# Role-conditioned adapters with layer norms around an attention and MLP block

A Trainium2 kernel in raw Bass, and a series of changes to it. Each change is traced through the code, then its result is given.

The kernel sorts 32 batch rows by role into eight 128-token windows; six hold one role each, and windows 4 and 5 take two adapter passes each. Layers 0, 2 and 3 run a chain per window (load, down, GELU, up, normalise), while layer 1 and the two MLPs work on token halves, the MLPs in five phases of which the last two take a quarter of the tokens each. PE, the scalar and Vector engines and Pool walk the one list that `plan` returns and run the steps their own `do` tables name, while the sync engine runs its own program, so order between engines comes from semaphores alone. PE writes eight fixed PSUM banks and its `take` waits for the semaphore of a bank's last reader; Vector and scalar engines read the banks, Pool computes `rstd` and does indirect DMA, and the sync engine streams weights. Rotating buffers such as the four `yB` slots are freed by counted waits like `out_done`.

## The inputs

The reference program's inputs, by name, type and shape:

~~~text
x: float32 [32, 32, 256]
itok_B_1_2: int32 [32]
itok_B_17_1546: int32 [32]
_lenS: int32 [32]
L0_cond_W_down: float32 [3, 256, 128]
L0_cond_b_down: float32 [3, 128]
L0_cond_W_up: float32 [3, 128, 256]
L0_cond_b_up: float32 [3, 256]
L0_cond_gamma: float32 [3, 256]
L0_cond_beta: float32 [3, 256]
L1_cond_Wq: float32 [256, 256]
L1_cond_Wk: float32 [256, 256]
L1_cond_Wv: float32 [256, 256]
L1_cond_Wp: float32 [256, 256]
L1_cond_bp: float32 [256]
L1_cond_cW1: float32 [256, 1024]
L1_cond_cb1: float32 [1024]
L1_cond_cW2: float32 [1024, 256]
L1_cond_cb2: float32 [256]
L1_cond_mW1: float32 [512, 1024]
L1_cond_mb1: float32 [1024]
L1_cond_mW2: float32 [1024, 256]
L1_cond_mb2: float32 [256]
L2_cond_W_down: float32 [3, 256, 128]
L2_cond_b_down: float32 [3, 128]
L2_cond_W_up: float32 [3, 128, 256]
L2_cond_b_up: float32 [3, 256]
L2_cond_gamma: float32 [3, 256]
L2_cond_beta: float32 [3, 256]
L3_cond_W_down: float32 [3, 256, 128]
L3_cond_b_down: float32 [3, 128]
L3_cond_W_up: float32 [3, 128, 256]
L3_cond_b_up: float32 [3, 256]
L3_cond_ln_w: float32 [3, 256]
L3_cond_ln_b: float32 [3, 256]
~~~

## The kernel

This version passes the check below. Parts that the changes do not touch are left out, as marked.

~~~python
from contextlib import ExitStack
import concourse.bass as bass
from concourse import mybir
F32 = mybir.dt.float32
F32R = mybir.dt.float32r
I32 = mybir.dt.int32
U32 = mybir.dt.uint32
ALU = mybir.AluOpType
ACT = mybir.ActivationFunctionType
X_AXIS = mybir.AxisListType.X
P = 128
B, S, D = 32, 32, 256
N = B * S
R = 3
KD = D // P
HID = 4 * D
JT = HID // P
HALF = N // 2
G = HALF // P
WB = P // S
WIN = N // P
MESSY = (4, 5)
FULL = WIN - len(MESSY)
PASSES = FULL + 2 * len(MESSY)
ORDER = {0: (0, 1, 2, 3, 6, 7, 4, 5), 2: tuple(range(WIN)), 3: tuple(range(WIN))}
HALF_FULL = 4
LAST = (WIN - 2, WIN - 1)
LN_EPS = 1e-5
SCALE = float(D) ** -0.5
BD, GAMMA0, BETA0, GAMMA2, BETA2 = (0, 1, 2), 3, 5, 7, 9
PER_ROLE = 11
BP = PER_ROLE * R
CB1, CB2 = BP + KD, BP + KD + JT
MB1, MB2 = CB2 + KD, CB2 + KD + JT
ROWS = MB2 + KD
XSLOTS, YSLOTS, WSLOTS, TSLOTS = 3, 4, 4, 8
LOAD_BANKS = (2, 2, 1, 2, 1, 2, 1, 2)
PROJECT_BANKS, SCORE_BANKS = (0, 4), (2, 7)
PHASES = ((0, HALF), (HALF, HALF), (0, HALF), (HALF, HALF // 2), (HALF + HALF // 2, HALF // 2))
STAGE = 3
def full_column(c):
    return c if c < MESSY[0] else c - len(MESSY)
def row_column(c):
    return FULL + c - MESSY[0] if c in MESSY else full_column(c)
def role_columns(c):
    if c in MESSY:
        return [FULL + 2 * (c - MESSY[0]) + n for n in range(2)]
    return [full_column(c)]
def place_of(layer, c):
    return ORDER[layer].index(c)
def like_done(layer, c):
    return 1 + sum((d in MESSY) == (c in MESSY) for d in ORDER[layer][:place_of(layer, c)])
def passes_of(layer):
    return [(c, column) for c in ORDER[layer] for column in role_columns(c)]
def pass_of(layer, c):
    return [n for n, (d, _) in enumerate(passes_of(layer)) if d == c]
def plan():
    steps = [("order",), ("chunk_vecs",), ("fold_transpose", 0), ("fold_transpose", 1), ("vectors",), ("fold", 0, 0), ("load", 0, 0),
             ("fold", 0, 1), ("fold_low", 0)]
    first = (("up0", 1), ("center0", 2), ("down0", 0), ("load0", -1), ("turn0", 3))
    last_a = (("down2", 0), ("down3", 2), ("center2", 1), ("finish3", 3))
    last_b = (("load2", -1), ("up2", 0), ("turn2", 1), ("up3", 2), ("close3", 2))
    def tick0(t):
        for name, late in first:
            if 0 <= t - late < WIN:
                steps.append((name[:-1], 0, ORDER[0][t - late]))
    for t in range(7):
        tick0(t)
# ... lines 69 to 94 left out
    steps.extend([("outer", 1, 0), ("weights", 8)])
    for j in range(JT):
        steps.append(("hidden", 2, j))
        if j == 3:
            steps.append(("weights", 9))
    steps.extend([("outer", 2, 0)])
    starts = {0: 0, 1: 1, 2: 2, 3: 3, 4: 6, 5: 7}
    def half_tick(n):
        for name, late in (last_a, last_b)[n % 2]:
            for c, start in starts.items():
                if start == n // 2 - late:
                    steps.append((name[:-1], int(name[-1]), c))
    n = -1
    for phase in (3, 4):
        for unit in [("hidden", phase, j) for j in range(JT)] + [("outer", phase, q) for q in range(4)]:
            steps.append(unit)
            if unit != ("hidden", 3, 0):
                half_tick(n)
                n += 1
    while n < 2 * (starts[MESSY[1]] + 4):
        half_tick(n)
        n += 1
    for name, layer in (("load", 2), ("down", 2), ("up", 2), ("center", 2), ("turn", 2), ("down", 3)):
        for c in LAST:
            steps.append((name, layer, c))
    for name, c in (("up", 0), ("close", 0), ("up", 1), ("finish", 0), ("close", 1), ("finish", 1)):
        steps.append((name, 3, LAST[c]))
    return steps
def build(nc, a, out):
    steps = plan()
    with ExitStack() as ctx:
        at = [(nc.sbuf_base + 31) // 32 * 32]
        def place(name, shape, dt, offset=None):
# ... lines 128 to 135 left out
        def sem(name):
            return ctx.enter_context(nc.semaphore(name))
        bank = [ctx.enter_context(nc.psum_tensor(f"bank{b}", [P, 512], F32)) for b in range(8)]
# ... lines 139 to 342 left out
        zB_rest = sem("zB_rest")
        downB_ps = sem("downB_ps")
        upB_ps = sem("upB_ps")
        varB_ready = sem("varB_ready")
        rstdB_ready = sem("rstdB_ready")
        out_ready = sem("out_ready")
        last_done = sem("last_done")
        values_ps = sem("values_ps")
        values_ready = sem("values_ready")
        x1_split = sem("x1_split")
        project_ps = sem("project_ps")
        y_ready = sem("y_ready")
        scores_ps = sem("scores_ps")
# ... lines 356 to 370 left out
        def lane_a(layer, c):
            return place_of(layer, c) + (WIN if layer else 0)
        def pass_a(layer, c):
            return [n + (PASSES if layer else 0) for n in pass_of(layer, c)]
        def like_a(layer, c):
            return like_done(layer, c) + ((len(MESSY) if c in MESSY else FULL) if layer else 0)
        def chain_bank(layer, c):
            if layer == 0:
                return 4 + place_of(0, c) % 3
            if layer == 2:
                return 4 + c % 2
            return 6 + c % 2 if c < 6 else 2 + c % 2
        def turn_bank(layer, c):
            return 7 if layer == 0 else chain_bank(2, c)
        def ring_bank(phase, j):
            return 2 + j % (3 if phase < 3 else 2)
        def x1_done(c):
            return (x1_rest, like_done(0, c)) if c in MESSY else (x1_window, KD * like_done(0, c))
        def zB_done(c):
            return (zB_rest, like_done(2, c)) if c in MESSY else (zB_ready, like_done(2, c))
        def first_final(c):
            return 1 + sum((c + 1) * P > tok for tok, _ in PHASES[3:])
        def half_of(phase):
            lo, width = PHASES[phase]
            return lo // HALF, slice(lo % HALF, lo % HALF + width)
        def rows(w, t):
            return a[w][t * P:(t + 1) * P, :]
        def four_tiles(w, t):
            return a[w][t * 4 * P:(t + 1) * 4 * P, :].rearrange("(k p) n -> p k n", p=P)
        def wide(slot):
            return stage[slot][:, :]
        def tiled(slot):
            return stage[slot][:, :].rearrange("p (k n) -> p k n", n=D)
# ... lines 404 to 408 left out
        for t in range(2 * KD):
            pieces.append((rows("L1_cond_mW1", t), wide, [w[:, t, :] for w in mw1]))
        for t in range(2):
            pieces.append((four_tiles("L1_cond_mW2", t), tiled, [w[:, 4 * t:4 * t + 4, :] for w in mw2]))
        def filling(p):
            return (p + 2) % STAGE, (p + 2) // STAGE + 1
        def load_row(eng, c, j):
            return eng.value_load(from_row_i[S * j:S * j + 1, row_column(c):row_column(c) + 1], min_val=0, max_val=N - S)
        def store(eng, c, j, row):
            eng.dma_start(out.rearrange("b s d -> (b s) d")[bass.ds(row, S), :],
                          yB[c % YSLOTS][S * j:S * (j + 1), :]).then_inc(last_done, 16)
        down_w = {0: "L0_cond_W_down", 2: "L2_cond_W_down", 3: "L3_cond_W_down"}
        up_w = {0: "L0_cond_W_up", 2: "L2_cond_W_up", 3: "L3_cond_W_up"}
        block = ctx.enter_context(nc.Block())
        @block.sync
        def _(sp):
            sp.dma_start(roles_i[:, :], a["itok_B_1_2"].partition_broadcast(P)).then_inc(ids_in, 16)
            sp.dma_start(role_col_i[:, 0:1], a["itok_B_1_2"].rearrange("(b o) -> b o", o=1)).then_inc(ids_in, 16)
            sp.dma_start(role_col_i[:, 1:2], a["itok_B_17_1546"].rearrange("(b o) -> b o", o=1)).then_inc(ids_in, 16)
            for n, pair in enumerate((("L1_cond_Wq", "L1_cond_Wk"), ("L1_cond_Wv", "L1_cond_Wp"))):
                for m, w in enumerate(pair):
                    sp.dma_start(tiled(n)[:, KD * m:KD * (m + 1), :],
                                 a[w].rearrange("(k p) n -> p k n", p=P)).then_inc(stage_in[n], 16)
            def piece(p):
                slot, _ = filling(p)
                src, view, _ = pieces[p]
                if p == 1:
                    sp.wait_ge(wT_ps, 2)
                elif p == 2:
                    sp.wait_ge(fold_ps, KD)
                elif p > 2:
                    sp.wait_ge(w_ready, p - STAGE + 1)
                sp.dma_start(view(slot), src).then_inc(stage_in[slot], 16)
            role = {}
            def load_role(column):
                role[column] = sp.value_load(chunk_role_i[0:1, column:column + 1], min_val=0, max_val=R - 1)
            def adapter_weights(layer, n):
                c, column = passes_of(layer)[n]
                if layer == 3:
                    slot, down, up, done = n % WSLOTS, wdB, wuB, wB_in
                    if n >= WSLOTS:
                        sp.wait_ge(upB_ps, place_of(3, passes_of(3)[n - WSLOTS][0]) + 1)
                else:
                    i = n + (PASSES if layer else 0)
                    slot, down, up, done = i % WSLOTS, wdA, wuA, wA_in
                    if i >= WSLOTS:
                        user, m = (0, i - WSLOTS) if i - WSLOTS < PASSES else (2, i - WSLOTS - PASSES)
                        sp.wait_ge(upA_ps, lane_a(user, passes_of(user)[m][0]) + 1)
                r = role[column]
                sp.dma_start(down[slot][:, :, :],
                             a[down_w[layer]].rearrange("r (k p) n -> r p k n", p=P)[bass.ds(r, 1), :, :, :]
                             .rearrange("r p k n -> (r p) k n")).then_inc(done[slot], 16)
                sp.dma_start(up[slot][:, :],
                             a[up_w[layer]][bass.ds(r, 1), :, :].rearrange("r p n -> (r p) n")).then_inc(done[slot], 16)
            sp.wait_ge(constants, 2)
            for m, w in enumerate(("L0_cond_b_up", "L2_cond_b_up", "L3_cond_b_up")):
                sp.dma_start(bu_rows[0:2 * R, m, :],
                             a[w].unsqueeze(0).to_broadcast([2, R, D])).then_inc(bu_late_in if m else bu_in, 16)
            piece(0)
            sp.wait_ge(chunks_ready, 1)
            for n in range(PASSES):
                if n == FULL:
                    sp.wait_ge(rest_roles_ready, 1)
                load_role(passes_of(0)[n][1])
                adapter_weights(0, n)
                if n == 7:
                    piece(1)
            for name, w in (("gamma3", "L3_cond_ln_w"), ("beta3", "L3_cond_ln_b")):
                sp.dma_start(table[name][:, :, :], a[w].partition_broadcast(P)).then_inc(tables_in, 16)
            piece(2)
            piece(3)
            for n in range(WSLOTS):
                adapter_weights(2, n)
                adapter_weights(3, n)
            for p in range(4, len(pieces)):
                piece(p)
            for n in range(WSLOTS, PASSES):
                adapter_weights(2, n)
                adapter_weights(3, n)
            sp.wait_ge(rows_in_ready, 1)
            row = {(c, j): load_row(sp, c, j) for c in LAST for j in range(0, 2)}
            for c in LAST:
                sp.wait_ge(out_ready, c + 1)
                for j in range(0, 2):
                    store(sp, c, j, row[c, j])
            sp.wait_ge(last_done, 16 * WB * len(LAST))
        @block.tensor
        def _(pe):
            read = [None] * 8
            def take(b, done, value):
                if read[b]:
                    pe.wait_ge(*read[b])
                read[b] = (done, value)
            def split_matmul(dst, w, x, first, last):
                pe.matmul(dst, w[0], x[0], start=first, stop=False)
                pe.matmul(dst, w[0], x[1], start=False, stop=False)
                return pe.matmul(dst, w[1], x[0], start=False, stop=last)
            def vectors():
                pe.wait_ge(constants, 2)
                pe.wait_ge(vectors_in, (3 + 4 * KD) * 16)
                pe.wait_ge(mlp_vectors_in, 5 * 16)
                take(0, vectors_ready, 1)
                pe.transpose(bank[0][:, 0:ROWS], vec_rows[:, :], ident[0:ROWS, 0:ROWS]).then_inc(vectors_ps, 1)
            def find_order():
                pe.wait_ge(sorts_ready, 1)
                take(1, rows_in_ready, 1)
                pe.matmul(bank[1][:, 0:FULL], seat[:, :], rows_of[:, :], start=True, stop=True).then_inc(order_ps, 1)
            def rest():
                pe.wait_ge(rest_sorts_ready, 1)
                pe.wait_ge(spread_ready, 1)
                take(0, rest_ready, 1)
                pe.matmul(bank[0][:, 0:4], seat2[:, :], rest_values[:, :], start=True, stop=True)
                pe.matmul(bank[0][:, 8:8 + 2 * WB], spread[:, 0, :], sorts[:, 16:24],
                          start=True, stop=True).then_inc(rest_ps, 1)
            def chunk_vectors():
                pe.wait_ge(role_hot_ready, 1)
                pe.wait_ge(vectors_in, (3 + 4 * KD) * 16)
                take(5, chunk_vecs_ready, 1)
                pe.matmul(bank[5][:, 0:PER_ROLE * FULL], vec_rows[0:PER_ROLE * R, :],
                          role_pick[:, :, :].rearrange("p v c -> p (v c)"), start=True, stop=True).then_inc(chunk_vecs_ps, 1)
# ... lines 529 to 533 left out
            def codes_sorted():
                pe.wait_ge(code_sorts_ready, 1)
                take(6, codes_ready, 1)
                pe.matmul(bank[6][:, 0:B], spread[:, 1, :], sorts[:, :], start=True, stop=True).then_inc(codes_ps, 1)
            def fold_transpose(part):
                pe.wait_ge(constants, 2)
                for n, (slot, half) in ((0, (0, 0)), (1, (0, 1))) if part == 0 else ((2, (1, 0)),):
                    pe.wait_ge(stage_in[slot], 32)
# ... lines 542 to 657 left out
            def hidden(phase, j):
                (h, cols), n = half_of(phase), phase * JT + j
                b = ring_bank(phase, j)
                take(b, g_high, n + 1)
                if phase < 2:
                    pe.wait_ge(w_ready, KD)
                    pe.wait_ge(ao_ready, KD * (h + 1))
                    w, x = cw1, [(ao[h], k) for k in range(KD)]
                else:
                    pe.wait_ge(w_ready, 8)
                    pe.wait_ge(cms_ready, KD * (h + 1))
                    w, x = mw1, [(ao[h], k) for k in range(KD)] + [(cms[h], k) for k in range(KD)]
                for k, (v, kk) in enumerate(x):
                    mm = split_matmul(bank[b][:, 0:PHASES[phase][1]], [u[:, k, j * P:(j + 1) * P] for u in w],
                                      [u[:, kk, cols] for u in v], k == 0, k == len(x) - 1)
                mm.then_inc(hidden_ps, 1)
# ... lines 674 to 695 left out
                  "hidden": hidden, "outer": outer}
            for name, *args in steps:
                if name in do:
                    do[name](*args)
        @block.scalar
        def _(act):
            for kind, w in enumerate(("L0_cond_b_down", "L2_cond_b_down", "L3_cond_b_down")):
                act.dma_start(vec_rows[R * kind:R * (kind + 1), :], a[w]).then_inc(vectors_in, 16)
            for v, w in ((GAMMA0, "L0_cond_gamma"), (BETA0, "L0_cond_beta"), (GAMMA2, "L2_cond_gamma"),
                         (BETA2, "L2_cond_beta")):
                for m in range(KD):
                    act.dma_start(vec_rows[R * (v + m):R * (v + m + 1), :],
                                  a[w][:, m * P:(m + 1) * P]).then_inc(vectors_in, 16)
            act.wait_ge(constants, 1)
            act.activation(gelu_first[:, :], part_col[:, :], ACT.Gelu)
            act.wait_ge(ids_in, 48)
            act.copy(spread[:, 0, :], role_col_i[:, 0:1].to_broadcast([B, P]))
            act.copy(spread[:, 1, :], role_col_i[:, 1:2].to_broadcast([B, P])).then_inc(spread_ready, 1)
            def chunk_vectors():
                act.wait_ge(chunk_vecs_ps, 1)
                act.copy(chunk_vecs[:, :, :].rearrange("p v c -> p (v c)"),
                         bank[5][:, 0:PER_ROLE * FULL]).then_inc(chunk_vecs_ready, 1)
            def seq_vectors():
                act.wait_ge(seq_vecs_ps, 1)
                act.copy(seq_vecs[:, :, :].rearrange("p v c -> p (v c)"),
                         bank[0][:, 0:PER_ROLE * 2 * WB]).then_inc(seq_vecs_ready, 1)
            def vectors():
                act.wait_ge(vectors_ps, 1)
                act.copy(vecs[:, :], bank[0][:, 0:ROWS]).then_inc(vectors_ready, 1)
            def fold_transpose(part):
                for n, w in ((0, "q"), (1, "k")) if part == 0 else ((2, "v"),):
                    act.wait_ge(wT_ps, n + 1)
                    act.copy(wT[w][:, :, :].rearrange("p t n -> p (t n)"), bank[2 + n][:, :]).then_inc(wT_ready, 1)
            def fold(n, m):
                if m < KD - 1:
                    return
                act.wait_ge(fold_ps, n + 1)
                act.copy((wqk, wvp)[n][0][:, :, :].rearrange("p k n -> p (k n)"), bank[2 * n + 1][:, :]).then_inc(fold_high, 1)
            def load(layer, c):
                if layer:
                    return
# ... lines 737 to 740 left out
                act.copy(xA[n % XSLOTS][:, :, :].rearrange("p k n -> p (k n)"),
                         bank[LOAD_BANKS[n]][:, 0:D]).then_inc(xA_ready, 1)
            def down(layer, c):
                if layer == 3:
                    act.wait_ge(downB_ps, c + 1)
# ... lines 746 to 755 left out
                if c not in MESSY:
                    act.activation(dst[:, 0, :], bank[chain_bank(layer, c)][:, D:D + P], ACT.Gelu,
                                   bias=chunk_vecs[:, BD[kind], full_column(c):full_column(c) + 1]).then_inc(done, 1)
                    return
                for part in range(2):
# ... lines 761 to 763 left out
                ins.then_inc(raw, 1)
            def turn0(c):
                if c in MESSY:
                    return
                act.wait_ge(normA_T_ps, place_of(0, c) + 1)
                for m in range(KD):
# ... lines 770 to 773 left out
                    ins.then_inc(x1_window, 1)
            def turn2(c):
                if c in MESSY:
                    return
# ... lines 778 to 785 left out
                ins.then_inc(zB_ready, 1)
            def values(h):
                for q in range(2):
                    act.wait_ge(values_ps, 2 * h + q + 1)
                    act.copy(values_tok[h][:, 2 * q:2 * q + 2, :].rearrange("p g n -> p (g n)"),
                             bank[2 + q][:, :]).then_inc(values_ready, 1)
            def project(h):
                if h:
                    act.wait_ge(scores_ps, h)
                for m in range(KD):
                    act.wait_ge(project_ps, KD * h + m + 1)
                    act.copy(y_T[:, m, :], bank[PROJECT_BANKS[h] + m][:, :]).then_inc(y_ready, 1)
            def scores(h):
                act.wait_ge(dots_ready, h + 1)
                act.activation(weighed[:, :, :].rearrange("p g n -> p (g n)"),
                               dots[:, :, :].rearrange("p g n -> p (g n)"), ACT.Exp, scale=SCALE).then_inc(exp_ready, 1)
            def mix(h):
                for m in range(KD):
                    act.wait_ge(mix_ps, KD * h + m + 1)
                    act.activation(ao[h][0][:, m, :], bank[m][:, :], ACT.Identity,
                                   bias=vecs[:, BP + m:BP + m + 1]).then_inc(ao_high, 1)
            row = {}
            def finish(layer, c):
                if c in LAST:
                    act.wait_ge(out_ready, c + 1)
                    for j in range(2, WB):
                        store(act, c, j, row[c, j])
            def hidden(phase, j):
                n, width = phase * JT + j, PHASES[phase][1]
                b = ring_bank(phase, j)
                if phase == 2 and j < 4:
                    if j == 0:
                        act.wait_ge(rows_in_ready, 1)
                    row[LAST[j // 2], 2 + j % 2] = load_row(act, LAST[j // 2], 2 + j % 2)
                act.wait_ge(hidden_ps, n + 1)
                bias = vecs[:, (CB1 if phase < 2 else MB1) + j:(CB1 if phase < 2 else MB1) + j + 1]
                if n >= 2:
                    act.wait_ge(g_ready, n - 1)
                act.activation(g_full[n % 2][:, 0:width], bank[b][:, 0:width], ACT.Gelu, bias=bias)
                if phase and j == 0:
                    act.wait_ge(outer_ps, KD * phase)
                act.activation(g[0][:, j, 0:width], bank[b][:, 0:width], ACT.Gelu,
                               bias=bias).then_inc(g_high, 1)
            def outer(phase, part):
                if phase < 2:
                    if phase:
                        act.wait_ge(outer_ps, 2 * KD)
                    for m in range(KD):
                        act.wait_ge(cms_full_ready, KD * phase + m + 1)
                        act.copy(cms[phase][0][:, m, :], cms_full[:, m, :]).then_inc(cms_high, 1)
            do = {"vectors": vectors, "chunk_vecs": chunk_vectors, "seq_vecs": seq_vectors, "fold_transpose": fold_transpose, "fold": fold,
                  "load": load, "down": down, "turn": lambda layer, c: (turn2 if layer else turn0)(c), "values": values, "finish": finish,
                  "project": project, "scores": scores, "mix": mix,
                  "hidden": hidden, "outer": outer}
            for name, *args in steps:
                if name in do:
                    do[name](*args)
        @block.vector
        def _(dve):
            own = [0]
            def link(ins):
                own[0] += 1
                ins.then_inc(dve_own, 1)
                dve.wait_ge(dve_own, own[0])
# ... lines 850 to 853 left out
            def find_windows():
                dve.wait_ge(constants, 1)
                dve.tensor_scalar(past_third[:, :], third_row[:, :], part_col[:, 0:1], None, ALU.is_le)
                link(dve.tensor_scalar(past[:, :], seq_from[:, :], part_col[:, 0:1], None, ALU.is_le))
# ... lines 858 to 868 left out
                dve.tensor_scalar(lower[:, :], count_row[0:B, :], part_col[0:B, 0:1], None, ALU.is_lt)
                dve.wait_ge(ids_in, 48)
                then(dve.tensor_scalar(roles[:, :], roles_i[:, :], 0.0, float(R - 1), ALU.max, ALU.min))
                then(dve.tensor_scalar(role_col[:, :], role_col_i[:, 0:1], 0.0, float(R - 1), ALU.max, ALU.min))
# ... lines 873 to 908 left out
            def find_order():
                dve.wait_ge(order_ps, 1)
                dve.tensor_scalar(from_row_i[:, 0:FULL], bank[1][:, 0:FULL], tok_col[:, 0:1], None,
                                  ALU.add).then_inc(rows_in_ready, 1)
                link(dve.tensor_scalar(hot_col[:, :], chunk_role[:, 0:FULL], role_row_of[:, 0:1], None, ALU.is_equal))
                dve.tensor_copy(hot[:, 0:MESSY[0], :], hot_col[:, 0:MESSY[0]].unsqueeze(2)
                                .to_broadcast([P, MESSY[0], P])).then_inc(hot_ready, 1)
            def sort_rest():
                link(dve.tensor_tensor(taken[:, :], bounds[0:B, 1:R + 1], bounds[0:B, 0:R], ALU.subtract))
                link(dve.scalar_tensor_tensor(out=left[:, :], in0=taken[:, :], scalar=-float(WB), in1=counts[0:B, 0:R],
                                              op0=ALU.mult, op1=ALU.add))
                link(dve.tensor_scalar(big[:, :], left[:, :], float(WB), None, ALU.is_ge))
                dve.tensor_tensor(left_big[:, :], left[:, :], big[:, :], ALU.mult)
                dve.tensor_scalar(offset[:, 0:1], left[:, 1:2], big[:, 0:1], None, ALU.mult)
                link(dve.tensor_scalar(left_last[:, :], left[:, 1:2], big[:, 2:3], None, ALU.mult))
                dve.tensor_scalar(offset[:, 1:2], left[:, 0:1], left_big[:, 0:1], left_big[:, 2:3], ALU.subtract, ALU.add)
                then(dve.tensor_scalar(offset[:, 2:3], left[:, 1:2], left_last[:, 0:1], left[:, 0:1],
                                       ALU.subtract, ALU.add))
                then(dve.tensor_tensor(back[:, :], range_of[:, 0:1], range_of[:, 1:2], ALU.subtract))
                then(dve.tensor_tensor(offset_pick[:, :], offset[:, :], role_of[:, :], ALU.mult))
                then(dve.scalar_tensor_tensor(out=rest_index[:, :], in0=back[:, :], scalar=float(WB),
                                              in1=counts[0:B, R:R + 1], op0=ALU.mult, op1=ALU.add))
                then(dve.tensor_reduce(offset_of[:, :], offset_pick[:, :], X_AXIS, ALU.add))
                link(dve.scalar_tensor_tensor(out=rest_place[:, :], in0=is_full[:, :], scalar=float(4 * B),
                                              in1=rest_index[:, :], op0=ALU.mult, op1=ALU.add))
                link(dve.tensor_scalar(sorts[:, 16:24], count_row[0:B, 0:2 * WB], offset_of[:, 0:1], rest_place[:, 0:1],
                                       ALU.subtract, ALU.is_equal))
                dve.tensor_reduce(rest_window[:, :], sorts[:, 16:24].rearrange("p (w j) -> p w j", j=WB), X_AXIS, ALU.add)
                link(dve.tensor_reduce(rest_seat[:, :], sorts[:, 16:24].rearrange("p (w j) -> p j w", j=WB), X_AXIS, ALU.add))
                dve.tensor_copy(seat2[:, :].rearrange("p (w s) -> p w s", s=S),
                                rest_seat[:, :].unsqueeze(2).to_broadcast([B, WB, S]))
                dve.tensor_scalar(rest_values[:, 0:2], rest_window[:, :], row_col[0:B, 0:1], None, ALU.mult)
                dve.tensor_scalar(rest_values[:, 2:4], rest_window[:, :], role_col[:, 0:1], None,
                                  ALU.mult).then_inc(rest_sorts_ready, 1)
# ... lines 943 to 965 left out
            def sort_codes():
                dve.tensor_scalar(full_window[:, :], window_of[:, :], is_full[:, 0:1], None, ALU.mult)
                link(dve.tensor_scalar(full_seat[:, :], count_row[0:B, 0:WB], in_four[:, 0:1], None, ALU.is_equal))
                for lo, first, n in ((0, 0, 4), (24, 4, 2)):
                    ins = dve.tensor_tensor(sorts[:, lo:lo + WB * n].rearrange("p (w j) -> p w j", j=WB),
                                            full_window[:, first:first + n].unsqueeze(2).to_broadcast([B, n, WB]),
                                            full_seat[:, :].unsqueeze(1).to_broadcast([B, n, WB]), ALU.mult)
                ins.then_inc(code_sorts_ready, 1)
# ... lines 974 to 981 left out
            def first_bias():
                dve.wait_ge(bu_in, 16)
                dve.tensor_copy(bu_high[:, 0, :], bu_rows[:, 0, :]).then_inc(bu_high_ready, 1)
                dve.wait_ge(bu_high_ready, 1)
                dve.scalar_tensor_tensor(out=bu[:, 0, :], in0=bu_high[:, 0, :].bitcast(F32), scalar=low_row[:, 0:1],
                                         in1=bu_rows[:, 0, :], op0=ALU.mult, op1=ALU.add).then_inc(bu_ready, 1)
# ... lines 988 to 1024 left out
            def down(layer, c):
# ... lines 1026 to 1034 left out
                dve.tensor_tensor(h, h, keep[:, c - MESSY[0], :, :].rearrange("p k j -> p (k j)").unsqueeze(2)
                                  .to_broadcast([P, 2 * WB, S]), ALU.mult).then_inc(done, 1)
            def turn(layer, c):
                if c not in MESSY:
                    return
# ... lines 1040 to 1052 left out
                dve.tensor_tensor(dst, dst, vec(n + KD), ALU.add).then_inc(done, 1)
            def up(layer, c):
                if layer == 3:
                    dve.wait_ge(upB_ps, c + 1)
                    moments(bank[chain_bank(3, c)][:, 0:D], statsB, mvB, rstdB, c % YSLOTS, varB_ready)
                else:
# ... lines 1059 to 1062 left out
                    moments(y, statsA, mvA, rstdA, k, varA_ready)
            def center(layer, c):
                i = lane_a(layer, c)
                k = i % YSLOTS
                dve.wait_ge(rstdA_ready, i + 1)
                if i >= YSLOTS:
                    dve.wait_ge(normA_T_ps, i - YSLOTS + 1)
                dve.tensor_scalar(yA[k][:, :], bank[chain_bank(layer, c)][:, 0:D], mvA[:, k, 0:1], rstdA[:, k, 1:2],
                                  ALU.subtract, ALU.mult).then_inc(normA_ready, 1)
            def tables_of(c):
                if c in MESSY:
                    return [token_table[name][c - MESSY[0]][:, :] for name in ("gamma3", "beta3")]
                r = role[full_column(c)]
                return [table[name][:, bass.ds(r, 1), :].rearrange("p r n -> p (r n)") for name in ("gamma3", "beta3")]
            def close(layer, c):
                k = c % YSLOTS
                if c == 0:
                    dve.wait_ge(tables_in, 2 * 16)
                if c == MESSY[0]:
                    dve.wait_ge(token_tables_in, 2 * len(MESSY) * 16)
                if c >= YSLOTS:
                    dve.wait_ge(out_done[k], 16 * (c // YSLOTS))
                dve.scalar_tensor_tensor(out=yB[k][:, :], in0=bank[chain_bank(3, c)][:, 0:D], scalar=mvB[:, k, 0:1],
                                         in1=tables_of(c)[0], op0=ALU.subtract, op1=ALU.mult).then_inc(normB_ready, 1)
            def finish(layer, c):
                k = c % YSLOTS
                dve.wait_ge(rstdB_ready, c + 1)
                dve.wait_ge(normB_ready, c + 1)
                dve.scalar_tensor_tensor(out=yB[k][:, :], in0=yB[k][:, :], scalar=rstdB[:, k, 1:2],
                                         in1=tables_of(c)[1], op0=ALU.mult, op1=ALU.add).then_inc(out_ready, 1)
            def split(h):
                dve.wait_ge(x1_window, KD * (HALF_FULL if h == 0 else FULL))
                if h:
                    dve.wait_ge(x1_rest, len(MESSY))
                if h:
                    dve.wait_ge(project_ps, KD * h)
                    dve.wait_ge(values_ps, 2 * h)
                src = x1T[:, :, h * HALF:(h + 1) * HALF]
                link(dve.tensor_copy(x1[0][:, :, :], src))
                dve.tensor_tensor(x1[1][:, :, :], src, x1[0][:, :, :].bitcast(F32), ALU.subtract).then_inc(x1_split, 1)
            def scores(h):
                dve.wait_ge(scores_ps, h + 1)
# ... lines 1105 to 1111 left out
                dve.tensor_tensor(dots[:, :, :], dots[:, :, :], peak[:, :].unsqueeze(2).to_broadcast([P, G, S]),
                                  ALU.subtract).then_inc(dots_ready, 1)
            def soften(h):
                dve.wait_ge(exp_ready, h + 1)
# ... lines 1116 to 1121 left out
                else:
                    dve.wait_ge(constants, 3)
                for q in range(WB):
                    lo, hi = S * q, S * (q + 1)
                    ins = dve.transpose(probs_T[lo:hi, :, lo:hi], probs[lo:hi, :, :])
                ins.then_inc(probs_ready, 1)
            def mix(h):
                for m in range(KD):
                    dve.wait_ge(ao_high, KD * h + m + 1)
                    dve.scalar_tensor_tensor(out=ao[h][1][:, m, :], in0=bank[m][:, :],
                                             scalar=vecs[:, BP + m:BP + m + 1], in1=ao[h][0][:, m, :].bitcast(F32),
                                             op0=ALU.add, op1=ALU.subtract).then_inc(ao_ready, 1)
            def hidden(phase, j):
                n, width = phase * JT + j, PHASES[phase][1]
                dve.wait_ge(g_high, n + 1)
                dve.tensor_tensor(g[1][:, j, 0:width], g_full[n % 2][:, 0:width], g[0][:, j, 0:width].bitcast(F32),
                                  ALU.subtract).then_inc(g_ready, 1)
                if n < FULL:
                    role[n] = dve.value_load(chunk_role_i[0:1, n:n + 1], min_val=0, max_val=R - 1)
            def outer(phase, part):
# ... lines 1142 to 1144 left out
                if phase < 2:
# ... lines 1146 to 1153 left out
                    for m in range(KD):
                        dve.wait_ge(cms_high, KD * phase + m + 1)
                        dve.tensor_tensor(cms[h][1][:, m, :], cms_full[:, m, :], cms[h][0][:, m, :].bitcast(F32),
                                          ALU.subtract).then_inc(cms_ready, 1)
                else:
                    lo, width = PHASES[phase]
                    dve.wait_ge(sum_ready, KD * (lo // HALF + 1))
                    for m in range(KD):
                        dve.wait_ge(outer_ps, KD * phase + m + 1)
                        part = x1T[:, m, lo:lo + width]
                        dve.scalar_tensor_tensor(out=part, in0=bank[m][:, 0:width],
                                                 scalar=vecs[:, MB2 + m:MB2 + m + 1], in1=part,
                                                 op0=ALU.add, op1=ALU.add).then_inc(x2_ready, 1)
            find_windows()
            do = {"order": lambda: (find_order(), sort_rest(), first_bias(), sort_codes()), "fold_low": fold, "rest": rest,
                   "codes": targets,
                  "weights": weights, "load": load, "down": down, "turn": turn, "up": up, "center": center, "close": close, "finish": finish,
                  "split": split, "scores": scores, "probs": soften, "mix": mix,
                  "hidden": hidden, "outer": outer}
            for name, *args in steps:
                if name in do:
                    do[name](*args)
        @block.gpsimd
        def _(pool):
            own = [0]
            def link(ins):
                own[0] += 1
                ins.then_inc(pool_own, 1)
                pool.wait_ge(pool_own, own[0])
            def iota(dst, pattern, base=0, mult=0):
                return pool.iota(dst, pattern, base=base, channel_multiplier=mult,
                                 allow_small_or_imprecise_dtypes=True)
# ... lines 1186 to 1188 left out
            iota(count_row[:, :], [[1, B]])
            iota(four_row[:, :], [[WB, 8]], WB - 1, 0)
            pool.memset(counts[:, :], 0.0)
            link(pool.memset(bounds[:, :], 0.0))
            pool.memset(bounds[:, R:R + 1], float(FULL))
            iota(row_col[:, :], [[0, 1]], 0, S).then_inc(constants, 1)
            pool.memset(power[:, :], -0.5)
            link(pool.memset(ident[:, :], 0.0))
            pool.memset(bu_rows[:, :, :], 0.0)
            pool.affine_select(out=ident[:, :], in_=ident[:, :], compare_op=ALU.not_equal, fill=1.0, base=0,
                               pattern=[[-1, P]], channel_multiplier=1).then_inc(constants, 1)
            iota(part_col2[:, :], [[0, 1]], P, 1)
            for row, w, n in ((BP, "L1_cond_bp", KD), (CB1, "L1_cond_cb1", JT), (CB2, "L1_cond_cb2", KD),
                              (MB1, "L1_cond_mb1", JT), (MB2, "L1_cond_mb2", KD)):
                pool.dma_start(vec_rows[row:row + n, :], a[w].rearrange("(n p) -> n p", p=P)).then_inc(mlp_vectors_in, 16)
            def weights(p):
                slot, _ = filling(p)
                _, view, parts = pieces[p]
                pool.wait_ge(w_high, p + 1)
                pool.tensor_tensor(parts[1], view(slot), parts[0].bitcast(F32), ALU.subtract).then_inc(w_ready, 1)
            def gather(c):
                n, column = place_of(0, c), row_column(c)
                pool.indirect_dma_start(
                    out=x_tok[n][:, :], out_offset=None, in_=a["x"].rearrange("b s d -> (b s) d"),
                    in_offset=bass.IndirectOffsetOnAxis(ap=from_row_i[:, column:column + 1], axis=0)
                    ).then_inc(x_in[n], 16)
            def find_order():
                pool.wait_ge(rows_in_ready, 1)
                for c in ORDER[0][0:FULL]:
                    gather(c)
                    if c == 3:
                        pool.memset(probs_T[:, :, :], 0.0).then_inc(constants, 1)
            def rest():
                pool.wait_ge(rest_rows_ready, 1)
                for c in MESSY:
                    gather(c)
            def fold_low(n):
                if n == 0:
                    return
                pool.wait_ge(token_roles_ready, 1)
                for name, w in (("gamma3", "L3_cond_ln_w"), ("beta3", "L3_cond_ln_b")):
                    for m in range(len(MESSY)):
                        pool.indirect_dma_start(
                            out=token_table[name][m][:, :], out_offset=None, in_=a[w],
                            in_offset=bass.IndirectOffsetOnAxis(ap=token_role_i[:, m:m + 1], axis=0)
                            ).then_inc(token_tables_in, 16)
            def rstd(var, k, ready, n, done):
                pool.wait_ge(ready, n)
                pool.tensor_tensor(var[:, k, 1:2], var[:, k, 0:1], power[:, :], ALU.pow).then_inc(done, 1)
            def up(layer, c):
                if layer == 3:
                    rstd(rstdB, c % YSLOTS, varB_ready, c + 1, rstdB_ready)
                else:
                    i = lane_a(layer, c)
                    rstd(rstdA, i % YSLOTS, varA_ready, i + 1, rstdA_ready)
            def finish(layer, c):
                if c in LAST:
                    return
                column = row_column(c)
                pool.wait_ge(out_ready, c + 1)
                pool.indirect_dma_start(
                    out=out.rearrange("b s d -> (b s) d"),
                    out_offset=bass.IndirectOffsetOnAxis(ap=from_row_i[:, column:column + 1], axis=0),
                    in_=yB[c % YSLOTS][:, :], in_offset=None,
                    bounds_check=N - 1, oob_is_err=False).then_inc(out_done[c % YSLOTS], 16)
            def outer(phase, part):
                if phase < 2:
                    for m in range(KD):
                        pool.wait_ge(cms_full_ready, KD * phase + m + 1)
                        half = x1T[:, m, phase * HALF:(phase + 1) * HALF]
                        pool.tensor_tensor(half, half, cms_full[:, m, :], ALU.add).then_inc(sum_ready, 1)
            do = {"order": find_order, "rest": rest, "fold_low": fold_low, "weights": weights, "up": up, "finish": finish, "outer": outer}
            for name, *args in steps:
                if name in do:
                    do[name](*args)
            for k in range(YSLOTS):
                pool.wait_ge(out_done[k], 16 * sum(c not in LAST for c in range(k, WIN, YSLOTS)))
def kernel(**inputs):
    import numpy as np
    import concourse.bacc as bacc
    from concourse.bass_utils import run_bass_kernel_spmd
    nc = bacc.Bacc("TRN2", target_bir_lowering=False, num_devices=1)
    arrays, aps = {}, {}
    for name, value in inputs.items():
        if name == "_lenS":
            continue
        v = np.ascontiguousarray(value)
        arrays[f"in_{name}"] = v
        aps[name] = nc.dram_tensor(f"in_{name}", v.shape, mybir.dt.from_np(v.dtype), kind="ExternalInput").ap()
    out = nc.dram_tensor("out", (B, S, D), F32, kind="ExternalOutput").ap()
    build(nc, aps, out)
    return run_bass_kernel_spmd(nc, [arrays], core_ids=[0]).results[0]["out"]
~~~

## The check

Each version is built for the chip and then run in the instruction-level simulator with its race detector on. The run must end, and the outputs must be finite and agree with the reference within bounds. A version can fail by a data race (a PSUM bank conflict among them), a semaphore race, a deadlock, NaN or inf, wrong values, a read of memory that it has not written, or a refusal by the build. The simulator fills memory that was never written with NaN and refuses most reads of bytes that still belong to an earlier tile.

## Change 1, to the kernel above

This one passes the check and is taken as given; a later change starts from it.

~~~diff
--- before.py
+++ after.py
@@ -1069,27 +1069,26 @@
                     dve.wait_ge(normA_T_ps, i - YSLOTS + 1)
                 dve.tensor_scalar(yA[k][:, :], bank[chain_bank(layer, c)][:, 0:D], mvA[:, k, 0:1], rstdA[:, k, 1:2],
                                   ALU.subtract, ALU.mult).then_inc(normA_ready, 1)
-            def tables_of(c):
-                if c in MESSY:
-                    return [token_table[name][c - MESSY[0]][:, :] for name in ("gamma3", "beta3")]
-                r = role[full_column(c)]
-                return [table[name][:, bass.ds(r, 1), :].rearrange("p r n -> p (r n)") for name in ("gamma3", "beta3")]
-            def close(layer, c):
+            def finish(layer, c):
                 k = c % YSLOTS
                 if c == 0:
                     dve.wait_ge(tables_in, 2 * 16)
-                if c == MESSY[0]:
-                    dve.wait_ge(token_tables_in, 2 * len(MESSY) * 16)
+                if c in MESSY:
+                    if c == MESSY[0]:
+                        dve.wait_ge(token_tables_in, 2 * len(MESSY) * 16)
+                    gamma, beta = (token_table[name][c - MESSY[0]][:, :] for name in ("gamma3", "beta3"))
+                else:
+                    r = role[full_column(c)]
+                    gamma, beta = (table[name][:, bass.ds(r, 1), :].rearrange("p r n -> p (r n)")
+                                   for name in ("gamma3", "beta3"))
+                dve.wait_ge(rstdB_ready, c + 1)
                 if c >= YSLOTS:
                     dve.wait_ge(out_done[k], 16 * (c // YSLOTS))
                 dve.scalar_tensor_tensor(out=yB[k][:, :], in0=bank[chain_bank(3, c)][:, 0:D], scalar=mvB[:, k, 0:1],
-                                         in1=tables_of(c)[0], op0=ALU.subtract, op1=ALU.mult).then_inc(normB_ready, 1)
-            def finish(layer, c):
-                k = c % YSLOTS
-                dve.wait_ge(rstdB_ready, c + 1)
+                                         in1=gamma, op0=ALU.subtract, op1=ALU.mult).then_inc(normB_ready, 1)
                 dve.wait_ge(normB_ready, c + 1)
                 dve.scalar_tensor_tensor(out=yB[k][:, :], in0=yB[k][:, :], scalar=rstdB[:, k, 1:2],
-                                         in1=tables_of(c)[1], op0=ALU.mult, op1=ALU.add).then_inc(out_ready, 1)
+                                         in1=beta, op0=ALU.mult, op1=ALU.add).then_inc(out_ready, 1)
             def split(h):
                 dve.wait_ge(x1_window, KD * (HALF_FULL if h == 0 else FULL))
                 if h:
@@ -1165,9 +1164,9 @@
                                                  scalar=vecs[:, MB2 + m:MB2 + m + 1], in1=part,
                                                  op0=ALU.add, op1=ALU.add).then_inc(x2_ready, 1)
             find_windows()
-            do = {"order": lambda: (find_order(), sort_rest(), first_bias(), sort_codes()), "fold_low": fold, "rest": rest,
-                   "codes": targets,
-                  "weights": weights, "load": load, "down": down, "turn": turn, "up": up, "center": center, "close": close, "finish": finish,
+            do = {"order": lambda: (find_order(), first_bias(), sort_rest()), "fold_low": fold, "rest": rest,
+                  "seq_vecs": sort_codes, "codes": targets,
+                  "weights": weights, "load": load, "down": down, "turn": turn, "up": up, "center": center, "finish": finish,
                   "split": split, "scores": scores, "probs": soften, "mix": mix,
                   "hidden": hidden, "outer": outer}
             for name, *args in steps:
~~~

## Change 2, to the kernel above

~~~diff
--- before.py
+++ after.py
@@ -460,19 +460,18 @@
                              .rearrange("r p k n -> (r p) k n")).then_inc(done[slot], 16)
                 sp.dma_start(up[slot][:, :],
                              a[up_w[layer]][bass.ds(r, 1), :, :].rearrange("r p n -> (r p) n")).then_inc(done[slot], 16)
-            sp.wait_ge(constants, 2)
+            sp.wait_ge(constants, 1)
             for m, w in enumerate(("L0_cond_b_up", "L2_cond_b_up", "L3_cond_b_up")):
                 sp.dma_start(bu_rows[0:2 * R, m, :],
                              a[w].unsqueeze(0).to_broadcast([2, R, D])).then_inc(bu_late_in if m else bu_in, 16)
-            piece(0)
             sp.wait_ge(chunks_ready, 1)
             for n in range(PASSES):
                 if n == FULL:
                     sp.wait_ge(rest_roles_ready, 1)
                 load_role(passes_of(0)[n][1])
                 adapter_weights(0, n)
-                if n == 7:
-                    piece(1)
+                if n in (4, 7):
+                    piece((4, 7).index(n))
             for name, w in (("gamma3", "L3_cond_ln_w"), ("beta3", "L3_cond_ln_b")):
                 sp.dma_start(table[name][:, :, :], a[w].partition_broadcast(P)).then_inc(tables_in, 16)
             piece(2)
~~~

The change lowers the sync engine's wait on `constants` from 2 to 1 before the `bu_rows` loads, and issues `piece(0)` after the fifth layer-0 adapter load instead of before them all. Two things are to be checked: whether Pool's memset of `bu_rows` is complete before those loads write it, and whether `adapter_weights(0, 4)` can get its `upA_ps` count without anything that needs `piece(0)`.

Pool raises `constants` to 1 on the `row_col` iota and to 2 on the `affine_select` of `ident`. Between them stand the memsets of `power` and `ident`, a `link` wait, and `pool.memset(bu_rows[:, :, :], 0.0)`. The sync engine's loads write `bu_rows[0:2 * R, m, :]`, six rows for each of three layers, and the one wait that ordered them after Pool now asks for 1.

Count 1 is reached before the memset of `bu_rows` is even issued. Two writes to rows 0 to 5, one from Pool and one by DMA, have no wait between them. A memset that lands last leaves zeros where `first_bias`, which waits for `bu_in` before its first read, expects the biases, so a chip is exposed too.

`adapter_weights(0, 4)` has `i` equal to `WSLOTS` and waits for `upA_ps` 1, window 0's up product. `piece(0)` fills stage slot 2, while `fold_transpose` waits on slots 0 and 1, loaded before the sync engine's first wait. The `bu_rows` loads precede that loop, and they already race.

Verdict: it fails with a data race.

Result: the version failed with a data race.

~~~text
RaceCondition: Single-core race (core 0)
WRITE(bu_rows_188) without proper synchronization with prior op WRITE(bu_rows_188) which is Pool instruction #17, but this WRITE is only synchronized with Pool instructions through #14. The current op is SDMA packets on HWDGE queue of SP (qSPDynamicHW) engines 0,1 (#7 on engine 0).
Prior Instruction I-3031 :  PL Memset wait:S[pool_own]>=2 out=[dt.float32@bu_rows_188_set:[[768, 128], [1, 768]]] mode=Const constant=0 
Current Instruction I-240 :  SP DMACopy wait:S[constants]>=1 out=[dt.float32@bu_rows_188_set:[[768, 6], [1, 1], [1, 256]]] in=[dt.float32@in_L0_cond_b_up_set:[[0, 2], [256, 3], [1, 256]]] queue=qSPDynamicHW mode=Copy oob_is_err=True cce_op=AluOpType.bypass single_packet=False ant_dge_precooked=False  update:S[bu_in]+=16
~~~

## Change 3, on top of change 1

~~~diff
--- before.py
+++ after.py
@@ -98,7 +98,7 @@
         if j == 3:
             steps.append(("weights", 9))
     steps.extend([("outer", 2, 0)])
-    starts = {0: 0, 1: 1, 2: 2, 3: 3, 4: 6, 5: 7}
+    starts = {0: 0, 1: 1, 2: 2, 3: 3, 4: 6, 5: 7, 6: 11, 7: 12}
     def half_tick(n):
         for name, late in (last_a, last_b)[n % 2]:
             for c, start in starts.items():
@@ -111,14 +111,9 @@
             if unit != ("hidden", 3, 0):
                 half_tick(n)
                 n += 1
-    while n < 2 * (starts[MESSY[1]] + 4):
+    while n < 2 * (starts[WIN - 1] + 5):
         half_tick(n)
         n += 1
-    for name, layer in (("load", 2), ("down", 2), ("up", 2), ("center", 2), ("turn", 2), ("down", 3)):
-        for c in LAST:
-            steps.append((name, layer, c))
-    for name, c in (("up", 0), ("close", 0), ("up", 1), ("finish", 0), ("close", 1), ("finish", 1)):
-        steps.append((name, 3, LAST[c]))
     return steps
 def build(nc, a, out):
     steps = plan()
@@ -346,7 +341,6 @@
         varB_ready = sem("varB_ready")
         rstdB_ready = sem("rstdB_ready")
         out_ready = sem("out_ready")
-        last_done = sem("last_done")
         values_ps = sem("values_ps")
         values_ready = sem("values_ready")
         x1_split = sem("x1_split")
@@ -412,11 +406,6 @@
             pieces.append((four_tiles("L1_cond_mW2", t), tiled, [w[:, 4 * t:4 * t + 4, :] for w in mw2]))
         def filling(p):
             return (p + 2) % STAGE, (p + 2) // STAGE + 1
-        def load_row(eng, c, j):
-            return eng.value_load(from_row_i[S * j:S * j + 1, row_column(c):row_column(c) + 1], min_val=0, max_val=N - S)
-        def store(eng, c, j, row):
-            eng.dma_start(out.rearrange("b s d -> (b s) d")[bass.ds(row, S), :],
-                          yB[c % YSLOTS][S * j:S * (j + 1), :]).then_inc(last_done, 16)
         down_w = {0: "L0_cond_W_down", 2: "L2_cond_W_down", 3: "L3_cond_W_down"}
         up_w = {0: "L0_cond_W_up", 2: "L2_cond_W_up", 3: "L3_cond_W_up"}
         block = ctx.enter_context(nc.Block())
@@ -467,7 +456,7 @@
             piece(0)
             sp.wait_ge(chunks_ready, 1)
             for n in range(PASSES):
-                if n == FULL:
+                if passes_of(0)[n] == (MESSY[0], FULL):
                     sp.wait_ge(rest_roles_ready, 1)
                 load_role(passes_of(0)[n][1])
                 adapter_weights(0, n)
@@ -485,13 +474,6 @@
             for n in range(WSLOTS, PASSES):
                 adapter_weights(2, n)
                 adapter_weights(3, n)
-            sp.wait_ge(rows_in_ready, 1)
-            row = {(c, j): load_row(sp, c, j) for c in LAST for j in range(0, 2)}
-            for c in LAST:
-                sp.wait_ge(out_ready, c + 1)
-                for j in range(0, 2):
-                    store(sp, c, j, row[c, j])
-            sp.wait_ge(last_done, 16 * WB * len(LAST))
         @block.tensor
         def _(pe):
             read = [None] * 8
@@ -804,19 +786,9 @@
                     act.wait_ge(mix_ps, KD * h + m + 1)
                     act.activation(ao[h][0][:, m, :], bank[m][:, :], ACT.Identity,
                                    bias=vecs[:, BP + m:BP + m + 1]).then_inc(ao_high, 1)
-            row = {}
-            def finish(layer, c):
-                if c in LAST:
-                    act.wait_ge(out_ready, c + 1)
-                    for j in range(2, WB):
-                        store(act, c, j, row[c, j])
             def hidden(phase, j):
                 n, width = phase * JT + j, PHASES[phase][1]
                 b = ring_bank(phase, j)
-                if phase == 2 and j < 4:
-                    if j == 0:
-                        act.wait_ge(rows_in_ready, 1)
-                    row[LAST[j // 2], 2 + j % 2] = load_row(act, LAST[j // 2], 2 + j % 2)
                 act.wait_ge(hidden_ps, n + 1)
                 bias = vecs[:, (CB1 if phase < 2 else MB1) + j:(CB1 if phase < 2 else MB1) + j + 1]
                 if n >= 2:
@@ -834,7 +806,7 @@
                         act.wait_ge(cms_full_ready, KD * phase + m + 1)
                         act.copy(cms[phase][0][:, m, :], cms_full[:, m, :]).then_inc(cms_high, 1)
             do = {"vectors": vectors, "chunk_vecs": chunk_vectors, "seq_vecs": seq_vectors, "fold_transpose": fold_transpose, "fold": fold,
-                  "load": load, "down": down, "turn": lambda layer, c: (turn2 if layer else turn0)(c), "values": values, "finish": finish,
+                  "load": load, "down": down, "turn": lambda layer, c: (turn2 if layer else turn0)(c), "values": values,
                   "project": project, "scores": scores, "mix": mix,
                   "hidden": hidden, "outer": outer}
             for name, *args in steps:
@@ -1164,8 +1136,8 @@
                                                  scalar=vecs[:, MB2 + m:MB2 + m + 1], in1=part,
                                                  op0=ALU.add, op1=ALU.add).then_inc(x2_ready, 1)
             find_windows()
-            do = {"order": lambda: (find_order(), first_bias(), sort_rest()), "fold_low": fold, "rest": rest,
-                  "seq_vecs": sort_codes, "codes": targets,
+            do = {"order": lambda: (find_order(), sort_rest(), first_bias(), sort_codes()), "fold_low": fold, "rest": rest,
+                   "codes": targets,
                   "weights": weights, "load": load, "down": down, "turn": turn, "up": up, "center": center, "finish": finish,
                   "split": split, "scores": scores, "probs": soften, "mix": mix,
                   "hidden": hidden, "outer": outer}
@@ -1213,7 +1185,7 @@
                     ).then_inc(x_in[n], 16)
             def find_order():
                 pool.wait_ge(rows_in_ready, 1)
-                for c in ORDER[0][0:FULL]:
+                for c in (d for d in ORDER[0] if d not in MESSY):
                     gather(c)
                     if c == 3:
                         pool.memset(probs_T[:, :, :], 0.0).then_inc(constants, 1)
@@ -1241,8 +1213,6 @@
                     i = lane_a(layer, c)
                     rstd(rstdA, i % YSLOTS, varA_ready, i + 1, rstdA_ready)
             def finish(layer, c):
-                if c in LAST:
-                    return
                 column = row_column(c)
                 pool.wait_ge(out_ready, c + 1)
                 pool.indirect_dma_start(
@@ -1261,7 +1231,7 @@
                 if name in do:
                     do[name](*args)
             for k in range(YSLOTS):
-                pool.wait_ge(out_done[k], 16 * sum(c not in LAST for c in range(k, WIN, YSLOTS)))
+                pool.wait_ge(out_done[k], 16 * len(range(k, WIN, YSLOTS)))
 def kernel(**inputs):
     import numpy as np
     import concourse.bacc as bacc
~~~

The change schedules windows 6 and 7 through `half_tick`, stores them by Pool's indirect DMA instead of the sync and scalar queues, and returns `sort_codes` to the `order` step. Two things are to be checked: whether `half_tick` emits every step of both windows in an order that all engines can complete, and whether `out_done` counts match the waits in `finish` and at Pool's end.

`half_tick` matches `n // 2 - late` against `starts`. Window 6, start 11, gets `load2` at n = 21, then one step per tick up to `down3` at 26, `up3` at 27 and `finish3` at 28; window 7 follows two ticks behind and ends at 30, inside the bound of 34.

Phases 3 and 4 have 24 units and the first takes no tick, so n = 21 follows `("outer", 4, 3)`, the last unit `first_final(6)` = 3 covers. Layer 2's bank 4 leaves window 4 at `turn2`, n = 15, before window 6's `down2` at 22. Layer 3's banks 2 and 3 were last used by `hidden(4, 6)` and `hidden(4, 7)`, at n = 16 and 17. Each producer stands earlier in the shared list. `sort_codes` runs in the first step, behind `order_ps` and `bu_in`, the order of the first kernel.

Slot `k` serves windows `k` and `k + 4`, each adding 16 to `out_done[k]`. For c >= 4 `finish` waits for 16, window `c - 4`'s store; Pool's end waits for 32. Columns 4 and 5 of `from_row_i` address windows 6 and 7. Both counts match.

Verdict: it passes the check.

Result: the version passed the check.

## Change 4, on top of change 3

~~~diff
--- before.py
+++ after.py
@@ -24,7 +24,6 @@
 PASSES = FULL + 2 * len(MESSY)
 ORDER = {0: (0, 1, 2, 3, 6, 7, 4, 5), 2: tuple(range(WIN)), 3: tuple(range(WIN))}
 HALF_FULL = 4
-LAST = (WIN - 2, WIN - 1)
 LN_EPS = 1e-5
 SCALE = float(D) ** -0.5
 BD, GAMMA0, BETA0, GAMMA2, BETA2 = (0, 1, 2), 3, 5, 7, 9
@@ -58,8 +57,8 @@
     steps = [("order",), ("chunk_vecs",), ("fold_transpose", 0), ("fold_transpose", 1), ("vectors",), ("fold", 0, 0), ("load", 0, 0),
              ("fold", 0, 1), ("fold_low", 0)]
     first = (("up0", 1), ("center0", 2), ("down0", 0), ("load0", -1), ("turn0", 3))
-    last_a = (("down2", 0), ("down3", 2), ("center2", 1), ("finish3", 3))
-    last_b = (("load2", -1), ("up2", 0), ("turn2", 1), ("up3", 2), ("close3", 2))
+    last_a = (("down2", 0), ("down3", 2), ("center2", 1), ("finish3", 4))
+    last_b = (("load2", -1), ("up2", 0), ("turn2", 1), ("up3", 2))
     def tick0(t):
         for name, late in first:
             if 0 <= t - late < WIN:
@@ -456,7 +455,7 @@
             piece(0)
             sp.wait_ge(chunks_ready, 1)
             for n in range(PASSES):
-                if passes_of(0)[n] == (MESSY[0], FULL):
+                if n == FULL:
                     sp.wait_ge(rest_roles_ready, 1)
                 load_role(passes_of(0)[n][1])
                 adapter_weights(0, n)
@@ -1163,12 +1162,12 @@
             link(pool.memset(bounds[:, :], 0.0))
             pool.memset(bounds[:, R:R + 1], float(FULL))
             iota(row_col[:, :], [[0, 1]], 0, S).then_inc(constants, 1)
-            pool.memset(power[:, :], -0.5)
             link(pool.memset(ident[:, :], 0.0))
             pool.memset(bu_rows[:, :, :], 0.0)
             pool.affine_select(out=ident[:, :], in_=ident[:, :], compare_op=ALU.not_equal, fill=1.0, base=0,
                                pattern=[[-1, P]], channel_multiplier=1).then_inc(constants, 1)
             iota(part_col2[:, :], [[0, 1]], P, 1)
+            pool.memset(power[:, :], -0.5)
             for row, w, n in ((BP, "L1_cond_bp", KD), (CB1, "L1_cond_cb1", JT), (CB2, "L1_cond_cb2", KD),
                               (MB1, "L1_cond_mb1", JT), (MB2, "L1_cond_mb2", KD)):
                 pool.dma_start(vec_rows[row:row + n, :], a[w].rearrange("(n p) -> n p", p=P)).then_inc(mlp_vectors_in, 16)
@@ -1185,7 +1184,7 @@
                     ).then_inc(x_in[n], 16)
             def find_order():
                 pool.wait_ge(rows_in_ready, 1)
-                for c in (d for d in ORDER[0] if d not in MESSY):
+                for c in ORDER[0][0:FULL]:
                     gather(c)
                     if c == 3:
                         pool.memset(probs_T[:, :, :], 0.0).then_inc(constants, 1)
~~~

The change runs `finish3` two half-ticks later, drops `LAST` and `close3`, moves Pool's memset of `power` below the `ident` and `part_col2` writes, and respells two selections. Two things are to be checked: whether a wait orders the memset of `power` before the first `rstd` reads it, and whether `finish` still posts `normB_ready` without a cycle with the `down3` step that reuses its bank.

`pool.memset(power[:, :], -0.5)` now follows the `affine_select` that posts `constants` 2, and it carries neither a `then_inc` nor a `link`. The first `rstd` reads `power` behind `pool.wait_ge(ready, n)`, with `varA_ready` at 1. That count comes from the Vector engine, whose chain back to Pool's compute work goes through `constants`, and count 2 covers Pool only up to the `affine_select`. The gathers behind `x_in` are issued after the memset, but a DMA's count does not show the memset complete.

So the read of `power` has no wait behind its write. On a chip each Q7 core reads only its own 16 partitions here and, by the Trainium skill's GPSIMD page, starts an instruction after its share of the one before; the rule broken is the race detector's.

At n = 8 window 2's `down3` stands ahead of window 0's `finish3`, and both use bank 6. `finish` needs `rstdB_ready` 1, from n = 5, not that `down3`, so no circle forms. Layer 0's `rstd` comes long before, and there the race stands.

Verdict: it fails with a data race.

Result: the version failed with a data race.

~~~text
RaceCondition: Single-core race (core 0)
READ(power_70) without proper synchronization with prior op WRITE(power_70) which is Pool instruction #19, but this READ is only synchronized with Pool instructions through #17.
Prior Instruction I-2916 :  PL Memset out=[dt.float32@power_70_set:[[1, 128], [1, 1]]] mode=Const constant=3204448256 
Current Instruction I-2950 :  PL TensorTensor wait:S[varA_ready]>=1 out=[dt.float32@rstdA_161_set+1:[[8, 128], [1, 1]]] in=[dt.float32@rstdA_161_set:[[8, 128], [1, 1]], dt.float32@power_70_set:[[1, 128], [1, 1]]] op=AluOpType.pow  update:S[rstdA_ready]++1
~~~

## Change 5, on top of change 3

~~~diff
--- before.py
+++ after.py
@@ -24,7 +24,6 @@
 PASSES = FULL + 2 * len(MESSY)
 ORDER = {0: (0, 1, 2, 3, 6, 7, 4, 5), 2: tuple(range(WIN)), 3: tuple(range(WIN))}
 HALF_FULL = 4
-LAST = (WIN - 2, WIN - 1)
 LN_EPS = 1e-5
 SCALE = float(D) ** -0.5
 BD, GAMMA0, BETA0, GAMMA2, BETA2 = (0, 1, 2), 3, 5, 7, 9
@@ -58,8 +57,8 @@
     steps = [("order",), ("chunk_vecs",), ("fold_transpose", 0), ("fold_transpose", 1), ("vectors",), ("fold", 0, 0), ("load", 0, 0),
              ("fold", 0, 1), ("fold_low", 0)]
     first = (("up0", 1), ("center0", 2), ("down0", 0), ("load0", -1), ("turn0", 3))
-    last_a = (("down2", 0), ("down3", 2), ("center2", 1), ("finish3", 3))
-    last_b = (("load2", -1), ("up2", 0), ("turn2", 1), ("up3", 2), ("close3", 2))
+    last_a = (("down2", 0), ("down3", 2), ("center2", 1), ("finish3", 4))
+    last_b = (("load2", -1), ("up2", 0), ("turn2", 1), ("up3", 2))
     def tick0(t):
         for name, late in first:
             if 0 <= t - late < WIN:
@@ -456,7 +455,7 @@
             piece(0)
             sp.wait_ge(chunks_ready, 1)
             for n in range(PASSES):
-                if passes_of(0)[n] == (MESSY[0], FULL):
+                if n == FULL:
                     sp.wait_ge(rest_roles_ready, 1)
                 load_role(passes_of(0)[n][1])
                 adapter_weights(0, n)
@@ -681,6 +680,11 @@
                     do[name](*args)
         @block.scalar
         def _(act):
+            act.wait_ge(constants, 2)
+            act.activation(gelu_first[:, :], part_col[:, :], ACT.Gelu)
+            act.wait_ge(ids_in, 48)
+            act.copy(spread[:, 0, :], role_col_i[:, 0:1].to_broadcast([B, P]))
+            act.copy(spread[:, 1, :], role_col_i[:, 1:2].to_broadcast([B, P])).then_inc(spread_ready, 1)
             for kind, w in enumerate(("L0_cond_b_down", "L2_cond_b_down", "L3_cond_b_down")):
                 act.dma_start(vec_rows[R * kind:R * (kind + 1), :], a[w]).then_inc(vectors_in, 16)
             for v, w in ((GAMMA0, "L0_cond_gamma"), (BETA0, "L0_cond_beta"), (GAMMA2, "L2_cond_gamma"),
@@ -688,11 +692,6 @@
                 for m in range(KD):
                     act.dma_start(vec_rows[R * (v + m):R * (v + m + 1), :],
                                   a[w][:, m * P:(m + 1) * P]).then_inc(vectors_in, 16)
-            act.wait_ge(constants, 1)
-            act.activation(gelu_first[:, :], part_col[:, :], ACT.Gelu)
-            act.wait_ge(ids_in, 48)
-            act.copy(spread[:, 0, :], role_col_i[:, 0:1].to_broadcast([B, P]))
-            act.copy(spread[:, 1, :], role_col_i[:, 1:2].to_broadcast([B, P])).then_inc(spread_ready, 1)
             def chunk_vectors():
                 act.wait_ge(chunk_vecs_ps, 1)
                 act.copy(chunk_vecs[:, :, :].rearrange("p v c -> p (v c)"),
@@ -1185,7 +1184,7 @@
                     ).then_inc(x_in[n], 16)
             def find_order():
                 pool.wait_ge(rows_in_ready, 1)
-                for c in (d for d in ORDER[0] if d not in MESSY):
+                for c in ORDER[0][0:FULL]:
                     gather(c)
                     if c == 3:
                         pool.memset(probs_T[:, :, :], 0.0).then_inc(constants, 1)
~~~

The change runs `finish3` two half-ticks later, drops `LAST` and `close3`, respells two selections, and puts the scalar engine's first activation and `spread` copies, now behind `constants` 2, ahead of its `vec_rows` loads. Two things are to be checked: whether `constants` and `ids_in` reach their values without needing those loads, and whether `normB_ready` frees `chain_bank(3, c)` without a cycle.

Pool posts `constants` 2 on the `affine_select` of `ident`; its printed work up to there waits only on its own `pool_own`. `ids_in` gets 3 × 16 = 48 from the sync engine's first three loads, ahead of any wait there. Neither reads `vec_rows`. Count 2 includes count 1, which already covered `part_col`, so the scalar engine passes both waits and issues all 11 loads, giving the 176 of `vectors_in` that PE asks for.

Start 0 with `("finish3", 4)` puts window 0's `finish` at n = 8, listed after window 2's `down3`, and both use bank 6. Until the count comes the Vector engine has window 3's `center2`, needing `rstdA_ready` 12 from n = 7, and then `finish`, needing `rstdB_ready` 1 from n = 5. Neither needs that `down3`, so `normB_ready` reaches 1. Windows 1 and 3 repeat this at n = 10 in bank 7.

Windows 2 and 3 finish at 12 and 14, before `down3` of 4 and 5 at 16 and 18. Window 7 finishes at 32, inside 34. `n == FULL` still picks pass `(4, 6)`, and the gathers stay 0, 1, 2, 3, 6, 7.

Verdict: it passes the check.

Result: the version passed the check.

## Change 6, on top of change 3

~~~diff
--- before.py
+++ after.py
@@ -22,9 +22,8 @@
 MESSY = (4, 5)
 FULL = WIN - len(MESSY)
 PASSES = FULL + 2 * len(MESSY)
-ORDER = {0: (0, 1, 2, 3, 6, 7, 4, 5), 2: tuple(range(WIN)), 3: tuple(range(WIN))}
+ORDER = {0: tuple(range(WIN)), 2: tuple(range(WIN)), 3: tuple(range(WIN))}
 HALF_FULL = 4
-LAST = (WIN - 2, WIN - 1)
 LN_EPS = 1e-5
 SCALE = float(D) ** -0.5
 BD, GAMMA0, BETA0, GAMMA2, BETA2 = (0, 1, 2), 3, 5, 7, 9
@@ -58,8 +57,8 @@
     steps = [("order",), ("chunk_vecs",), ("fold_transpose", 0), ("fold_transpose", 1), ("vectors",), ("fold", 0, 0), ("load", 0, 0),
              ("fold", 0, 1), ("fold_low", 0)]
     first = (("up0", 1), ("center0", 2), ("down0", 0), ("load0", -1), ("turn0", 3))
-    last_a = (("down2", 0), ("down3", 2), ("center2", 1), ("finish3", 3))
-    last_b = (("load2", -1), ("up2", 0), ("turn2", 1), ("up3", 2), ("close3", 2))
+    last_a = (("down2", 0), ("down3", 2), ("center2", 1), ("finish3", 4))
+    last_b = (("load2", -1), ("up2", 0), ("turn2", 1), ("up3", 2))
     def tick0(t):
         for name, late in first:
             if 0 <= t - late < WIN:
@@ -1185,7 +1184,7 @@
                     ).then_inc(x_in[n], 16)
             def find_order():
                 pool.wait_ge(rows_in_ready, 1)
-                for c in (d for d in ORDER[0] if d not in MESSY):
+                for c in ORDER[0][0:FULL]:
                     gather(c)
                     if c == 3:
                         pool.memset(probs_T[:, :, :], 0.0).then_inc(constants, 1)
~~~

The change puts layer 0 in natural window order, makes Pool's first gathers `ORDER[0][0:FULL]`, drops `LAST` and `close3`, and runs `finish3` two half-ticks later. Two things are to be checked: whether `find_order` and `rest` on Pool together gather each window once from written `from_row_i` columns, and whether `normB_ready` frees `chain_bank(3, c)` without a cycle.

With `ORDER[0]` natural, `ORDER[0][0:FULL]` is 0, 1, 2, 3, 4, 5. `gather(c)` reads `from_row_i` at `row_column(c)`, which for windows 4 and 5 gives columns 6 and 7. `find_order` on Pool waits only for `rows_in_ready`, posted by the write of `from_row_i[:, 0:FULL]`, columns 0 to 5. The rows of the messy windows are guarded by `rest_rows_ready`, for which Pool waits only in `rest`; their sort ends in `rest_sorts_ready`, posted by `sort_rest` after `rows_in_ready`.

Pool issues four gathers and the memset of `probs_T`, then `gather(4)`, whose offsets are column 6, not yet written. A second fault follows: `rest` gathers 4 and 5 again, and windows 6 and 7 are gathered by neither. It is met later, since `find_order` serves the first step of the list.

In the layer 3 schedule, window 0's `finish3` at n = 8 stands after window 2's `down3` on bank 6, yet before it posts `normB_ready` it waits for `tables_in` and for `rstdB_ready` 1 from n = 5, not for that `down3`, so `normB_ready` arrives. The unwritten column is read long before that.

Verdict: it reads memory that it has not written, or goes out of bounds.

Result: the version read memory that it had not written, or went out of bounds.

~~~text
RuntimeError: Attempt to read data for sbuf tensor from_row_i_102 (id: 59) accessed memory that's uninitialized
~~~
